# A change to a kernel

A Trainium2 kernel in Tile. Each change is traced through the code before it is run; then its result is given, and at the end why.

## The inputs

From the reference program:

~~~python
kernel_name = 'mk_xattn_ffn_d1_seqx_r8_0ba293'
~~~

The reference program's inputs, by name, type and shape:

~~~text
x: float32 [32, 64, 512]
ctx_4096: float32 [32, 64, 512]
L0_xattn_Wq: float32 [64, 64]
L0_xattn_bq: float32 [64]
L0_xattn_Wk: float32 [64, 64]
L0_xattn_bk: float32 [64]
L0_xattn_Wv: float32 [64, 64]
L0_xattn_bv: float32 [64]
L0_xattn_Wo: float32 [64, 64]
L0_xattn_bo: float32 [64]
L0_ffn_gate_w: int32 [512, 1792]
L0_ffn_gate_z: int32 [4, 1792]
L0_ffn_gate_s: float32 [4, 1792]
L0_ffn_up_w: int32 [512, 1792]
L0_ffn_up_z: int32 [4, 1792]
L0_ffn_up_s: float32 [4, 1792]
L0_ffn_down_w: int32 [1792, 512]
L0_ffn_down_z: int32 [14, 512]
L0_ffn_down_s: float32 [14, 512]
~~~

## The kernel

This version passes the check below.

~~~python
from contextlib import ExitStack
import concourse.bass as bass
import concourse.tile as tile
from concourse import mybir
from concourse.bass import ts
from concourse.masks import make_identity
from concourse._compat import with_exitstack
F32 = mybir.dt.float32
F32R = mybir.dt.float32r
I32 = mybir.dt.int32
U32 = mybir.dt.uint32
AF = mybir.ActivationFunctionType
ALU = mybir.AluOpType
AX = mybir.AxisListType
EPS = 1e-5
N_MAX = 4095.0
S_MIN, S_MAX = 2.0**-40, 2.0**40
@with_exitstack
def kernel_body(
    ctx: ExitStack,
    tc: tile.TileContext,
    x: bass.AP,
    ctx_4096: bass.AP,
    Wq: bass.AP,
    bq: bass.AP,
    Wk: bass.AP,
    bk: bass.AP,
    Wv: bass.AP,
    bv: bass.AP,
    Wo: bass.AP,
    bo: bass.AP,
    gate_w: bass.AP,
    gate_z: bass.AP,
    gate_s: bass.AP,
    up_w: bass.AP,
    up_z: bass.AP,
    up_s: bass.AP,
    down_w: bass.AP,
    down_z: bass.AP,
    down_s: bass.AP,
    out: bass.AP,
):
    nc = tc.nc
    B, D, L = x.shape
    I = gate_w.shape[1]
    P = 128
    NH, HD = 8, L // 8
    KT = L // P
    FC = I // P
    LC = L // P
    NPAIR = B // 2
    PB = 4
    NBLK = NPAIR // PB
    TB = PB * P
    LANES = 2
    SCALE = 1.0 / HD**0.5
    x_rows = x.rearrange("(n b) d l -> (b d) n l", b=2)
    c_rows = ctx_4096.rearrange("(n b) d l -> (b d) n l", b=2)
    o_rows = out.rearrange("(n b) d l -> (b d) n l", b=2)
    dram = ctx.enter_context(tc.tile_pool(name="dram", bufs=1, space=bass.MemoryType.DRAM))
    x1_dram = dram.tile([P, NPAIR, L], F32, name="x1_dram")
    nd_dram = dram.tile([P, FC, L], F32, name="nd_dram")
    keep = ctx.enter_context(tc.tile_pool(name="keep", bufs=1))
    flag = keep.tile([1, 1], I32, tag="flag", name="flag")
    ident = keep.tile([P, P], F32, tag="ident", name="ident")
    nhalf = keep.tile([P, 1], F32, tag="nhalf", name="nhalf")
    small = ctx.enter_context(tc.tile_pool(name="small", bufs=LANES))
    def layernorm(dst: bass.AP, src: bass.AP, name: str):
        st = small.tile([P, nc.vector.BN_STATS_DIM], F32, tag="st", name=f"st_{name}")
        mv = small.tile([P, nc.vector.BN_AGGR_DIM], F32, tag="mv", name=f"mv_{name}")
        rs = small.tile([P, 1], F32, tag="rs", name=f"rs_{name}")
        nc.vector.bn_stats(st, src)
        nc.vector.bn_aggr(mv, st)
        nc.vector.tensor_scalar(rs, mv[:, 1:2], EPS, None, ALU.add)
        nc.gpsimd.tensor_tensor(rs, rs, nhalf, ALU.pow)
        nc.vector.tensor_scalar(dst, src, mv[:, 0:1], rs, ALU.subtract, ALU.mult)
    with ExitStack() as fast:
        const = fast.enter_context(tc.tile_pool(name="const", bufs=1))
        rows = fast.enter_context(tc.tile_pool(name="rows", bufs=2))
        att = fast.enter_context(tc.tile_pool(name="att", bufs=LANES))
        blk = fast.enter_context(tc.tile_pool(name="blk", bufs=2))
        stage = fast.enter_context(tc.tile_pool(name="stage", bufs=4))
        hid = fast.enter_context(tc.tile_pool(name="hid", bufs=3))
        ps_gu = fast.enter_context(tc.tile_pool(name="ps_gu", bufs=4, space=bass.MemoryType.PSUM))
        ps_d = fast.enter_context(tc.tile_pool(name="ps_d", bufs=2, space=bass.MemoryType.PSUM))
        ps_at = fast.enter_context(tc.tile_pool(name="ps_at", bufs=2, space=bass.MemoryType.PSUM))
        xr, hTh, hTl = {}, {}, {}
        def load_rows(p: int):
            xr[p] = rows.tile([P, L], F32, tag="x", name=f"x_{p}", bufs=4)
            nc.sync.dma_start(xr[p], x_rows[:, p, :])
        for p in range(LANES):
            load_rows(p)
        make_identity(nc, ident)
        nc.gpsimd.memset(nhalf, -0.5)
        w_nat = att.tile([P, 4, P], F32, tag="eT", name="w_nat")
        nc.vector.memset(w_nat, 0.0)
        for i, w in enumerate((Wq, Wk, Wv, Wo)):
            for b in range(2):
                nc.scalar.dma_start(w_nat[ts(b, D), i, ts(b, D)], w)
        bqk = const.tile([P, 2, D], F32, tag="bqk", name="bqk")
        for i, bias in enumerate((bq, bk)):
            nc.scalar.dma_start(bqk[:, i, :], bias.partition_broadcast(P))
        bvo = const.tile([P, 2], F32, tag="bvo", name="bvo")
        for i, bias in enumerate((bv, bo)):
            for b in range(2):
                nc.scalar.dma_start(bvo[ts(b, D), i : i + 1], bias.unsqueeze(1))
        zf = const.tile([2 * KT, I], F32R, tag="zf", name="zf")
        zdf = const.tile([FC, L], F32R, tag="zdf", name="zdf")
        CW = 512
        wide = [(c, min(CW, I - c)) for c in range(0, I, CW)]
        for at, n in wide:
            zi = stage.tile([P, CW], U32, tag="w", name=f"zi_{at}").bitcast(I32)
            nc.scalar.dma_start(zi[0:KT, :n], gate_z[:, at : at + n])
            nc.scalar.dma_start(zi[KT : 2 * KT, :n], up_z[:, at : at + n])
            nc.scalar.copy(zf[:, at : at + n], zi[0 : 2 * KT, :n])
        zdi = stage.tile([P, CW], U32, tag="w", name="zdi").bitcast(I32)
        nc.scalar.dma_start(zdi[:FC, :], down_z)
        nc.scalar.copy(zdf, zdi[:FC, :])
        NS = KT * FC
        s_nat = const.tile([NS, 3, P], F32, tag="s_nat", name="s_nat")
        for m, s in enumerate((gate_s, up_s, down_s)):
            nc.scalar.dma_start(s_nat[:, m, :], s.rearrange("g (c p) -> (g c) p", p=P))
        pw = ps_gu.tile([P, 4, P], F32, tag="gu", name="pw")
        for i in range(4):
            nc.tensor.transpose(pw[:, i, :], w_nat[:, i, :], ident)
        w_bd = const.tile([P, 4, P], F32, tag="w_bd", name="w_bd")
        nc.vector.tensor_copy(w_bd, pw)
        WQ, WK, WV, WO = (w_bd[:, i, :] for i in range(4))
        kbds, vbds = [], []
        for i in range(LANES):
            k = const.tile([P, KT, 2, P], F32, tag=f"kbd{i}", name=f"kbd{i}")
            v = const.tile([P, KT, 2, P], F32, tag=f"vbd{i}", name=f"vbd{i}")
            nc.gpsimd.memset(k, 0.0)
            nc.gpsimd.memset(v, 0.0)
            kbds.append(k)
            vbds.append(v)
        pS = ps_gu.tile([P, 3, NS], F32, tag="gu", name="pS")
        for m in range(3):
            nc.tensor.transpose(pS[:, m, :], s_nat[:, m, :], ident[:NS, :NS])
        s_all = const.tile([P, 3, NS], F32, tag="s_all", name="s_all")
        s_inv = const.tile([P, 3, NS], F32, tag="s_inv", name="s_inv")
        s_q = const.tile([P, 3, NS], F32, tag="s_q", name="s_q")
        nc.vector.tensor_copy(s_all, pS)
        nc.vector.reciprocal(s_inv, s_all)
        nc.vector.tensor_copy(s_q, s_all)
        n = NS - FC
        nc.vector.tensor_tensor(
            s_q[:, 0:2, 0:n], s_all[:, 0:2, 0:n], s_inv[:, 0:2, FC:], ALU.mult
        )
        def gu_scale(m: int, g: int, f: int) -> bass.AP:
            return s_q[:, m, g * FC + f : g * FC + f + 1]
        def d_scale(f: int, l: int) -> bass.AP:
            return s_all[:, 2, f * LC + l : f * LC + l + 1]
        ng = const.tile([P, KT, I], F32R, tag="ng", name="ng")
        nu = const.tile([P, KT, I], F32R, tag="nu", name="nu")
        ident_r = const.tile([16, 16], F32R, tag="ident_r", name="ident_r")
        nc.vector.tensor_copy(ident_r, ident[0:16, 0:16])
        n_steps = 2 * KT * len(wide) + FC
        n_top = const.tile([P, n_steps], F32, tag="n_top", name="n_top")
        def integers(dst: bass.AP, w: bass.AP, z: bass.AP, r: int, n: int, idx: int, name: str):
            w_sb = stage.tile([P, CW], U32, tag="w", name=f"w_{name}")
            nc.sync.dma_start(w_sb[:, :n].bitcast(I32), w)
            pz = ps_at.tile([P, CW], F32, tag="at", name=f"pz_{name}")
            k = z.shape[0]
            nc.tensor.matmul(
                pz[:, :n], ident_r[0:k, r : r + 1].to_broadcast([k, P]), z, start=True, stop=True
            )
            nc.vector.tensor_tensor_reduce(
                dst,
                w_sb[:, :n],
                pz[:, :n],
                scale=1.0,
                scalar=0.0,
                op0=ALU.subtract,
                op1=ALU.max,
                accum_out=n_top[:, idx : idx + 1],
            )
        def weight_steps():
            idx = 0
            for at, n in wide:
                for g in range(KT):
                    for m, (dst, w) in enumerate(((ng, gate_w), (nu, up_w))):
                        c = slice(at, at + n)
                        integers(
                            dst[:, g, c], w[ts(g, P), c], zf[:, c], m * KT + g, n, idx, f"{m}_{g}_{at}"
                        )
                        idx += 1
                        yield
                for f in range(at // P, (at + n) // P):
                    nd = stage.tile([P, L], F32R, tag="nd", name=f"nd_{f}", bufs=2)
                    integers(nd, down_w[ts(f, P), :], zdf, f, L, idx, f"d_{f}")
                    nc.sync.dma_start(nd_dram[:, f, :], nd.bitcast(F32))
                    idx += 1
                    yield
        def attention(p: int):
            t, i = divmod(p, PB)
            lane = p % LANES
            kbd, vbd = kbds[lane], vbds[lane]
            ps, tag = (ps_gu, "gu") if t == 0 else (ps_at, "at")
            def bank(shape: list[int], name: str):
                return ps.tile(shape, F32, tag=tag, name=f"{name}_{p}")
            c_sb = att.tile([P, L], F32, tag="c", name=f"c_{p}")
            nc.sync.dma_start(c_sb, c_rows[:, p, :])
            if p + LANES < NPAIR:
                load_rows(p + LANES)
            xn = att.tile([P, L], F32, tag="xn", name=f"xn_{p}")
            layernorm(xn, xr[p], f"a{p}")
            yield
            qT = att.tile([P, KT, 2, D], F32, tag="qT", name=f"qT_{p}")
            pk = bank([P, KT, 2, D], "pk")
            for c in range(KT):
                nc.tensor.matmul(pk[:, c, :, :], c_sb[:, ts(c, P)], WK, start=True, stop=True)
            for h in range(2):
                nc.vector.tensor_tensor(
                    kbd[ts(h, HD), :, :, ts(h, HD)].rearrange("p c b d -> p (c b) d"),
                    pk[ts(h, HD), :, :, :].rearrange("p c b d -> p (c b) d"),
                    bqk[ts(h, HD), 1, :].unsqueeze(1).to_broadcast([HD, 2 * KT, D]),
                    ALU.add,
                )
            yield
            pq = bank([P, KT, 2, D], "pq")
            for c in range(KT):
                nc.tensor.matmul(pq[:, c, :, :], xn[:, ts(c, P)], WQ, start=True, stop=True)
            nc.vector.tensor_tensor(
                qT.rearrange("p c b d -> p (c b) d"),
                pq.rearrange("p c b d -> p (c b) d"),
                bqk[:, 0, :].unsqueeze(1).to_broadcast([P, 2 * KT, D]),
                ALU.add,
            )
            yield
            pv = bank([P, 2, KT, HD], "pv")
            c_heads = c_sb.rearrange("p (c h k) -> p c h k", h=2, k=HD)
            for b in range(2):
                for h in range(2):
                    nc.tensor.matmul(
                        pv[ts(h, D), b, :, :],
                        WV[:, ts(b, D)],
                        c_heads[:, :, h, :],
                        start=True,
                        stop=True,
                    )
            for h in range(2):
                nc.scalar.activation(
                    vbd[ts(h, D), :, :, ts(h, HD)].rearrange("p c b k -> p b c k"),
                    pv[ts(h, D), :, :, :],
                    AF.Identity,
                    bias=bvo[ts(h, D), 0:1],
                )
            yield
            pss = bank([P, NH, D], "pss")
            for c in range(KT):
                for b in range(2):
                    nc.tensor.matmul(
                        pss[ts(b, D), 2 * c : 2 * c + 2, :].rearrange("p h e -> p (h e)"),
                        qT[:, c, b, :],
                        kbd[:, c, b, :],
                        start=True,
                        stop=True,
                    )
            mx = small.tile([P, NH], F32, tag="mx", name=f"mx_{p}")
            sm = small.tile([P, NH], F32, tag="sm", name=f"sm_{p}")
            e_sb = att.tile([P, NH, D], F32, tag="e", name=f"e_{p}")
            nc.vector.tensor_reduce(mx, pss, AX.X, ALU.max)
            nc.vector.tensor_tensor(
                e_sb, pss, mx.unsqueeze(2).to_broadcast([P, NH, D]), ALU.subtract
            )
            nc.scalar.activation(e_sb, e_sb, AF.Exp, scale=SCALE)
            yield
            nc.vector.tensor_reduce(sm, e_sb, AX.X, ALU.add)
            nc.vector.reciprocal(sm, sm)
            nc.gpsimd.tensor_tensor(
                e_sb, e_sb, sm.unsqueeze(2).to_broadcast([P, NH, D]), ALU.mult
            )
            yield
            pe = bank([P, KT, P], "pe")
            e_2d = e_sb.rearrange("p h e -> p (h e)")
            for c in range(KT):
                nc.tensor.matmul(pe[:, c, :], e_2d[:, ts(c, P)], WO, start=True, stop=True)
            eT = att.tile([P, KT, P], F32, tag="eT", name=f"eT_{p}")
            nc.scalar.copy(eT, pe)
            yield
            po = bank([P, L], "po")
            for c in range(KT):
                for b in range(2):
                    nc.tensor.matmul(
                        po[ts(b, D), ts(c, P)],
                        eT[:, c, ts(b, D)],
                        vbd[:, c, b, :],
                        start=True,
                        stop=True,
                    )
            nc.vector.scalar_tensor_tensor(xr[p], po, bvo[:, 1:2], xr[p], ALU.add, ALU.add)
            nc.sync.dma_start(x1_dram[:, p, :], xr[p])
            xn2 = att.tile([P, L], F32, tag="xn", name=f"xn2_{p}")
            layernorm(xn2, xr[p], f"f{p}")
            yield
            ph = bank([P, KT, P], "ph")
            for c in range(KT):
                nc.tensor.transpose(ph[:, c, :], xn2[:, ts(c, P)], ident)
            hi, lo = hTh[t][:, :, ts(i, P)], hTl[t][:, :, ts(i, P)]
            nc.scalar.copy(hi, ph)
            nc.vector.tensor_tensor(lo, ph, hi.bitcast(F32), ALU.subtract)
        def attention_steps(t: int):
            hTh[t] = blk.tile([P, KT, TB], F32R, tag="hTh", name=f"hTh_{t}")
            hTl[t] = blk.tile([P, KT, TB], F32R, tag="hTl", name=f"hTl_{t}")
            waiting = [attention(p) for p in range(t * PB, (t + 1) * PB)]
            active = []
            while active or waiting:
                if not active:
                    active = [waiting.pop(0) for _ in range(LANES)]
                for g in list(active):
                    if next(g, g) is g:
                        active.remove(g)
                yield
        h_hi, h_lo, y_sb, nd_sb = {}, {}, {}, {}
        def scale_bank(engine, bank: bass.AP, by: bass.AP):
            if engine is nc.scalar:
                nc.scalar.activation(bank, bank, AF.Copy, scale=by)
            else:
                nc.vector.tensor_scalar(bank, bank, by, None, ALU.mult)
        def gate_up(t: int, f: int):
            hi, lo = hTh[t], hTl[t]
            name = f"{t}_{f}"
            pg = ps_gu.tile([P, TB], F32, tag="gu", name=f"pg_{name}")
            pu = ps_gu.tile([P, TB], F32, tag="gu", name=f"pu_{name}")
            for g in range(KT):
                for m, acc, w in ((0, pg, ng), (1, pu, nu)):
                    for half in (hi, lo):
                        nc.tensor.matmul(
                            acc,
                            w[:, g, ts(f, P)],
                            half[:, g, :],
                            start=(g == 0 and half is hi),
                            stop=(g == KT - 1 and half is lo),
                            skip_group_check=True,
                        )
                    by = gu_scale(m, g, f)
                    if g < KT - 1:
                        scale_bank(nc.vector if m and g == 0 and f % 2 else nc.scalar, acc, by)
                    elif m == 0:
                        g_sb = hid.tile([P, TB], F32, tag="g", name=f"g_{name}", bufs=2)
                        nc.scalar.activation(g_sb, acc, AF.Silu, scale=by)
                    else:
                        h_sb = hid.tile([P, TB], F32, tag="h", name=f"h_{name}", bufs=2)
                        nc.vector.scalar_tensor_tensor(h_sb, acc, by, g_sb, ALU.mult, ALU.mult)
                        hh = hid.tile([P, TB], F32R, tag="hh", name=f"hh_{name}")
                        hl = hid.tile([P, TB], F32R, tag="hl", name=f"hl_{name}")
                        nc.gpsimd.tensor_copy(hh, h_sb)
                        nc.gpsimd.tensor_tensor(hl, h_sb, hh.bitcast(F32), ALU.subtract)
                        h_hi[t, f], h_lo[t, f] = hh, hl
                yield
        def load_down(t: int, f: int):
            w = hid.tile([P, L], F32R, tag="wd", name=f"wd_{t}_{f}")
            nc.sync.dma_start(w.bitcast(F32), nd_dram[:, f, :])
            nd_sb[t, f] = w
        def down(t: int, f: int):
            for l in range(LC):
                if f == 0:
                    y_sb[t, l] = hid.tile([P, TB], F32, tag="y", name=f"y_{t}_{l}", bufs=2 * LC)
                y = y_sb[t, l]
                pd = ps_d.tile([P, TB], F32, tag="d", name=f"pd_{t}_{f}_{l}")
                w = nd_sb[t, f][:, ts(l, P)]
                nc.tensor.matmul(pd, w, h_hi[t, f], start=True, stop=False)
                nc.tensor.matmul(pd, w, h_lo[t, f], start=False, stop=True)
                by = d_scale(f, l)
                if f == 0:
                    nc.scalar.activation(y, pd, AF.Copy, scale=by)
                else:
                    nc.vector.scalar_tensor_tensor(y, pd, by, y, ALU.mult, ALU.add)
                yield
        def finish(t: int):
            for i in range(PB):
                p = t * PB + i
                r = rows.tile([P, L], F32, tag="r", name=f"r_{p}")
                nc.sync.dma_start(r, x1_dram[:, p, :])
                py = ps_at.tile([P, L], F32, tag="at", name=f"py_{p}")
                for l in range(LC):
                    nc.tensor.transpose(py[:, ts(l, P)], y_sb[t, l][:, ts(i, P)], ident)
                nc.vector.tensor_tensor(r, py, r, ALU.add)
                nc.sync.dma_start(o_rows[:, p, :], r)
                yield
        def advance(steps, n: int = 1):
            for _ in range(n):
                next(steps, None)
        def chain(*gens):
            for g in gens:
                yield from g
        weights = weight_steps()
        for i, _ in enumerate(attention_steps(0)):
            advance(weights, i % 2)
        def gu_chain(first: int):
            for n in range(first, NBLK * FC, 2):
                yield from gate_up(*divmod(n, FC))
        def d_chain():
            for n in range(NBLK * FC):
                yield from down(*divmod(n, FC))
        lanes = [gu_chain(0), gu_chain(1)]
        downs = d_chain()
        attend, finishing = iter(()), iter(())
        ROUNDS = 2 * FC
        LAG = 6
        AHEAD = 4
        done = object()
        for r in range(NBLK * ROUNDS + LAG):
            t, k = divmod(r, ROUNDS)
            if k == 0 and t + 1 < NBLK:
                attend = attention_steps(t + 1)
            if k == LAG and t > 0:
                finishing = finish(t - 1)
            n, odd = divmod(r - LAG + AHEAD, 2)
            if not odd and 0 <= n < NBLK * FC:
                load_down(*divmod(n, FC))
            next(lanes[0], done)
            if r >= 2:
                next(lanes[1], done)
            if r >= LAG:
                advance(downs, 2)
            advance(weights, 2)
            if k % 4 != 3:
                advance(attend)
            advance(finishing)
        for _ in finish(NBLK - 1):
            pass
        ok = const.tile([P, 4], F32, tag="ok", name="ok")
        s_abs = const.tile([P, 3 * NS], F32, tag="s_abs", name="s_abs")
        s_2d = s_all.rearrange("p m n -> p (m n)")
        nc.vector.tensor_scalar(s_abs, s_2d, -1.0, None, ALU.mult)
        nc.vector.tensor_tensor(s_abs, s_abs, s_2d, ALU.max)
        s_ok = const.tile([P, 3 * NS], F32, tag="s_ok", name="s_ok")
        nc.vector.tensor_scalar(s_ok, s_abs, S_MIN, None, ALU.is_ge)
        nc.vector.tensor_scalar(s_abs, s_abs, S_MAX, None, ALU.is_le)
        nc.vector.tensor_tensor(s_ok, s_ok, s_abs, ALU.mult)
        nc.vector.memset(ok, 1.0)
        nc.vector.tensor_reduce(ok[:, 0:1], s_ok, AX.X, ALU.min)
        top = const.tile([P, 1], F32, tag="top", name="top")
        nc.vector.tensor_reduce(top, n_top, AX.X, ALU.max)
        nc.vector.tensor_scalar(ok[:, 1:2], top, N_MAX, None, ALU.is_le)
        z_top = const.tile([2 * KT, 2], F32, tag="z_top", name="z_top")
        nc.vector.tensor_reduce(z_top[:, 0:1], zf.bitcast(F32), AX.X, ALU.max, apply_absolute_value=True)
        nc.vector.tensor_scalar(ok[: 2 * KT, 2:3], z_top[:, 0:1], N_MAX, None, ALU.is_le)
        zd_top = const.tile([FC, 1], F32, tag="zd_top", name="zd_top")
        nc.vector.tensor_reduce(zd_top, zdf.bitcast(F32), AX.X, ALU.max, apply_absolute_value=True)
        nc.vector.tensor_scalar(ok[:FC, 3:4], zd_top, N_MAX, None, ALU.is_le)
        nc.vector.tensor_reduce(top, ok, AX.X, ALU.min)
        ones = const.tile([P, 1], F32, tag="ones", name="ones")
        nc.vector.memset(ones, 1.0)
        p_ok = ps_at.tile([1, 1], F32, tag="at", name="p_ok")
        nc.tensor.matmul(p_ok, top, ones, start=True, stop=True)
        nc.vector.tensor_scalar(flag, p_ok, float(P), None, ALU.not_equal)
    with tc.If(nc.values_load(flag, min_val=0, max_val=1) != 0), ExitStack() as slow:
        const = slow.enter_context(tc.tile_pool(name="f_const", bufs=1))
        work = slow.enter_context(tc.tile_pool(name="f_work", bufs=2))
        ps = slow.enter_context(
            tc.tile_pool(name="f_ps", bufs=2, space=bass.MemoryType.PSUM)
        )
        wg = const.tile([P, KT, I], F32, tag="wg", name="f_wg")
        wu = const.tile([P, KT, I], F32, tag="wu", name="f_wu")
        wd = const.tile([P, FC, L], F32, tag="wd", name="f_wd")
        def dequantise(dst: bass.AP, w: bass.AP, z: bass.AP, s: bass.AP, n: int, name: str):
            w_sb = work.tile([P, CW], I32, tag="w", name=f"f_w_{name}")
            z_sb = work.tile([P, CW], I32, tag="z", name=f"f_z_{name}")
            s_sb = work.tile([P, CW], F32, tag="s", name=f"f_s_{name}")
            nc.sync.dma_start(w_sb[:, :n], w)
            nc.sync.dma_start(z_sb[:, :n], z.partition_broadcast(P))
            nc.sync.dma_start(s_sb[:, :n], s.partition_broadcast(P))
            nc.vector.tensor_tensor(dst, w_sb[:, :n], z_sb[:, :n], ALU.subtract)
            nc.vector.tensor_tensor(dst, dst, s_sb[:, :n], ALU.mult)
        for at, n in wide:
            c = slice(at, at + n)
            for g in range(KT):
                dequantise(wg[:, g, c], gate_w[ts(g, P), c], gate_z[g, c], gate_s[g, c], n, f"g{g}{at}")
                dequantise(wu[:, g, c], up_w[ts(g, P), c], up_z[g, c], up_s[g, c], n, f"u{g}{at}")
        for f in range(FC):
            dequantise(wd[:, f, :], down_w[ts(f, P), :], down_z[f, :], down_s[f, :], L, f"d{f}")
        for p in range(NPAIR):
            xp = work.tile([P, L], F32, tag="x", name=f"f_x_{p}")
            nc.sync.dma_start(xp, x1_dram[:, p, :])
            xn = work.tile([P, L], F32, tag="xn", name=f"f_xn_{p}")
            layernorm(xn, xp, f"s{p}")
            ph = ps.tile([P, KT, P], F32, tag="ph", name=f"f_ph_{p}")
            for c in range(KT):
                nc.tensor.transpose(ph[:, c, :], xn[:, ts(c, P)], ident)
            hT = work.tile([P, KT, P], F32, tag="hT", name=f"f_hT_{p}")
            nc.scalar.copy(hT, ph)
            h_sb = work.tile([P, FC, P], F32, tag="h", name=f"f_h_{p}")
            for f in range(FC):
                pg = ps.tile([P, 2, P], F32, tag="gu", name=f"f_gu_{p}_{f}")
                for m, w in enumerate((wg, wu)):
                    for k in range(KT):
                        nc.tensor.matmul(
                            pg[:, m, :], w[:, k, ts(f, P)], hT[:, k, :], start=(k == 0), stop=(k == KT - 1)
                        )
                g_sb = work.tile([P, P], F32, tag="g", name=f"f_g_{p}_{f}")
                nc.scalar.activation(g_sb, pg[:, 0, :], AF.Silu)
                nc.vector.tensor_tensor(h_sb[:, f, :], g_sb, pg[:, 1, :], ALU.mult)
            pd = ps.tile([P, L], F32, tag="pd", name=f"f_pd_{p}")
            for f in range(FC):
                nc.tensor.matmul(pd, h_sb[:, f, :], wd[:, f, :], start=(f == 0), stop=(f == FC - 1))
            nc.vector.tensor_tensor(xp, pd, xp, ALU.add)
            nc.sync.dma_start(o_rows[:, p, :], xp)
_INS = [
    "x",
    "ctx_4096",
    "L0_xattn_Wq",
    "L0_xattn_bq",
    "L0_xattn_Wk",
    "L0_xattn_bk",
    "L0_xattn_Wv",
    "L0_xattn_bv",
    "L0_xattn_Wo",
    "L0_xattn_bo",
    "L0_ffn_gate_w",
    "L0_ffn_gate_z",
    "L0_ffn_gate_s",
    "L0_ffn_up_w",
    "L0_ffn_up_z",
    "L0_ffn_up_s",
    "L0_ffn_down_w",
    "L0_ffn_down_z",
    "L0_ffn_down_s",
]
_OUTS = [((32, 64, 512), "float32")]
def kernel(**inputs):
    import numpy as _np
    import concourse.bacc as _bacc
    import concourse.tile as _tile
    from concourse import mybir as _mybir
    from concourse.bass_utils import run_bass_kernel_spmd as _run
    nc = _bacc.Bacc("TRN2", target_bir_lowering=False, num_devices=1)
    arrays, args = {}, []
    for name in _INS:
        a = _np.ascontiguousarray(inputs[name])
        arrays[f"in_{name}_dram"] = a
        args.append(
            nc.dram_tensor(
                f"in_{name}_dram", a.shape, _mybir.dt.from_np(a.dtype), kind="ExternalInput"
            ).ap()
        )
    for i, (shape, dtype) in enumerate(_OUTS):
        dt = _mybir.dt.from_np(_np.dtype(dtype))
        args.append(nc.dram_tensor(f"out_{i}_dram", shape, dt, kind="ExternalOutput").ap())
    with _tile.TileContext(nc) as tc:
        kernel_body(tc, *args)
    r = _run(nc, [arrays], core_ids=[0])
    got = tuple(r.results[0][f"out_{i}_dram"] for i in range(len(_OUTS)))
    return got[0]
~~~

## The check

Each version is built for the chip and then run in the instruction-level simulator with its race detector on. The run must end, and the outputs must be finite and agree with the reference within bounds. A version can fail by a data race, a semaphore race, a deadlock, NaN or inf, wrong values, a read of memory that it has not written, or a refusal by the build. The simulator fills memory that was never written with NaN and refuses most reads of bytes that still belong to an earlier tile. Tile gives a tile its slot at its first write; tiles of one tag take their slots in the order in which the code first writes them, while other ready work may be reordered; a deadlock over slots is found when the kernel is built.

## Change 1, to the kernel above

~~~diff
--- before.py
+++ after.py
@@ -126,14 +126,6 @@
         w_bd = const.tile([P, 4, P], F32, tag="w_bd", name="w_bd")
         nc.vector.tensor_copy(w_bd, pw)
         WQ, WK, WV, WO = (w_bd[:, i, :] for i in range(4))
-        kbds, vbds = [], []
-        for i in range(LANES):
-            k = const.tile([P, KT, 2, P], F32, tag=f"kbd{i}", name=f"kbd{i}")
-            v = const.tile([P, KT, 2, P], F32, tag=f"vbd{i}", name=f"vbd{i}")
-            nc.gpsimd.memset(k, 0.0)
-            nc.gpsimd.memset(v, 0.0)
-            kbds.append(k)
-            vbds.append(v)
         pS = ps_gu.tile([P, 3, NS], F32, tag="gu", name="pS")
         for m in range(3):
             nc.tensor.transpose(pS[:, m, :], s_nat[:, m, :], ident[:NS, :NS])
@@ -194,8 +186,6 @@
                     yield
         def attention(p: int):
             t, i = divmod(p, PB)
-            lane = p % LANES
-            kbd, vbd = kbds[lane], vbds[lane]
             ps, tag = (ps_gu, "gu") if t == 0 else (ps_at, "at")
             def bank(shape: list[int], name: str):
                 return ps.tile(shape, F32, tag=tag, name=f"{name}_{p}")
@@ -206,64 +196,57 @@
             xn = att.tile([P, L], F32, tag="xn", name=f"xn_{p}")
             layernorm(xn, xr[p], f"a{p}")
             yield
+            kT = att.tile([P, KT, 2, D], F32, tag="kT", name=f"kT_{p}")
             qT = att.tile([P, KT, 2, D], F32, tag="qT", name=f"qT_{p}")
-            pk = bank([P, KT, 2, D], "pk")
-            for c in range(KT):
-                nc.tensor.matmul(pk[:, c, :, :], c_sb[:, ts(c, P)], WK, start=True, stop=True)
-            for h in range(2):
+            v = att.tile([P, 2, KT, HD], F32, tag="v", name=f"v_{p}")
+            for dst, src, w, qk, nm in ((kT, c_sb, WK, 1, "pk"), (qT, xn, WQ, 0, "pq")):
+                pp = bank([P, KT, 2, D], nm)
+                for c in range(KT):
+                    nc.tensor.matmul(pp[:, c, :, :], src[:, ts(c, P)], w, start=True, stop=True)
                 nc.vector.tensor_tensor(
-                    kbd[ts(h, HD), :, :, ts(h, HD)].rearrange("p c b d -> p (c b) d"),
-                    pk[ts(h, HD), :, :, :].rearrange("p c b d -> p (c b) d"),
-                    bqk[ts(h, HD), 1, :].unsqueeze(1).to_broadcast([HD, 2 * KT, D]),
+                    dst.rearrange("p c b d -> p (c b) d"),
+                    pp.rearrange("p c b d -> p (c b) d"),
+                    bqk[:, qk, :].unsqueeze(1).to_broadcast([P, 2 * KT, D]),
                     ALU.add,
                 )
-            yield
-            pq = bank([P, KT, 2, D], "pq")
-            for c in range(KT):
-                nc.tensor.matmul(pq[:, c, :, :], xn[:, ts(c, P)], WQ, start=True, stop=True)
-            nc.vector.tensor_tensor(
-                qT.rearrange("p c b d -> p (c b) d"),
-                pq.rearrange("p c b d -> p (c b) d"),
-                bqk[:, 0, :].unsqueeze(1).to_broadcast([P, 2 * KT, D]),
-                ALU.add,
-            )
-            yield
-            pv = bank([P, 2, KT, HD], "pv")
+                yield
             c_heads = c_sb.rearrange("p (c h k) -> p c h k", h=2, k=HD)
-            for b in range(2):
-                for h in range(2):
+            pv = [bank([P, KT, HD], f"pv{b}") for b in range(2)]
+            for h in range(2):
+                for b in range(2):
                     nc.tensor.matmul(
-                        pv[ts(h, D), b, :, :],
-                        WV[:, ts(b, D)],
-                        c_heads[:, :, h, :],
+                        pv[b][ts(h, D), :, :],
+                        WV[ts(b, D), ts(b, D)],
+                        c_heads[ts(b, D), :, h, :],
                         start=True,
                         stop=True,
                     )
-            for h in range(2):
-                nc.scalar.activation(
-                    vbd[ts(h, D), :, :, ts(h, HD)].rearrange("p c b k -> p b c k"),
-                    pv[ts(h, D), :, :, :],
-                    AF.Identity,
-                    bias=bvo[ts(h, D), 0:1],
-                )
+            for b in range(2):
+                nc.scalar.activation(v[:, b, :, :], pv[b], AF.Identity, bias=bvo[:, 0:1])
             yield
-            pss = bank([P, NH, D], "pss")
+            pss = [bank([P, KT, D], f"ps{h}") for h in range(2)]
             for c in range(KT):
                 for b in range(2):
-                    nc.tensor.matmul(
-                        pss[ts(b, D), 2 * c : 2 * c + 2, :].rearrange("p h e -> p (h e)"),
-                        qT[:, c, b, :],
-                        kbd[:, c, b, :],
-                        start=True,
-                        stop=True,
-                    )
-            mx = small.tile([P, NH], F32, tag="mx", name=f"mx_{p}")
+                    for h in range(2):
+                        nc.tensor.matmul(
+                            pss[h][ts(b, D), c, :],
+                            qT[ts(h, HD), c, b, :],
+                            kT[ts(h, HD), c, b, :],
+                            start=True,
+                            stop=True,
+                        )
+            mx = small.tile([P, 2, KT], F32, tag="mx", name=f"mx_{p}")
             sm = small.tile([P, NH], F32, tag="sm", name=f"sm_{p}")
             e_sb = att.tile([P, NH, D], F32, tag="e", name=f"e_{p}")
-            nc.vector.tensor_reduce(mx, pss, AX.X, ALU.max)
-            nc.vector.tensor_tensor(
-                e_sb, pss, mx.unsqueeze(2).to_broadcast([P, NH, D]), ALU.subtract
-            )
+            e_heads = e_sb.rearrange("p (c h) e -> p c h e", h=2)
+            for h in range(2):
+                nc.vector.tensor_reduce(mx[:, h, :], pss[h], AX.X, ALU.max)
+                nc.vector.tensor_tensor(
+                    e_heads[:, :, h, :],
+                    pss[h],
+                    mx[:, h, :].unsqueeze(2).to_broadcast([P, KT, D]),
+                    ALU.subtract,
+                )
             nc.scalar.activation(e_sb, e_sb, AF.Exp, scale=SCALE)
             yield
             nc.vector.tensor_reduce(sm, e_sb, AX.X, ALU.add)
@@ -279,17 +262,21 @@
             eT = att.tile([P, KT, P], F32, tag="eT", name=f"eT_{p}")
             nc.scalar.copy(eT, pe)
             yield
-            po = bank([P, L], "po")
+            po = [bank([P, KT, HD], f"po{h}") for h in range(2)]
+            x_heads = xr[p].rearrange("p (c h k) -> p c h k", h=2, k=HD)
             for c in range(KT):
                 for b in range(2):
-                    nc.tensor.matmul(
-                        po[ts(b, D), ts(c, P)],
-                        eT[:, c, ts(b, D)],
-                        vbd[:, c, b, :],
-                        start=True,
-                        stop=True,
-                    )
-            nc.vector.scalar_tensor_tensor(xr[p], po, bvo[:, 1:2], xr[p], ALU.add, ALU.add)
+                    for h in range(2):
+                        nc.tensor.matmul(
+                            po[h][ts(b, D), c, :],
+                            eT[ts(h, D), c, ts(b, D)],
+                            v[ts(h, D), b, c, :],
+                            start=True,
+                            stop=True,
+                        )
+            for h in range(2):
+                x_h = x_heads[:, :, h, :]
+                nc.vector.scalar_tensor_tensor(x_h, po[h], bvo[:, 1:2], x_h, ALU.add, ALU.add)
             nc.sync.dma_start(x1_dram[:, p, :], xr[p])
             xn2 = att.tile([P, L], F32, tag="xn", name=f"xn2_{p}")
             layernorm(xn2, xr[p], f"f{p}")
~~~

### Trace

**Step 1. The hunks.** Sizes: B=32, D=64, L=512, P=128, HD=64, KT=4, NPAIR=16, PB=4.
- Hunk 1 removes `kbd0/1` and `vbd0/1` (const pool) and their four GpSimd memsets.
- Hunk 2 removes the lane lookup of `kbd, vbd`.
- Hunk 3a adds SBUF tags `kT` [128,4,2,64] and `v` [128,2,4,64] in `att` (bufs 2), and merges K and Q into one loop with one yield each.
- Hunk 3b splits `pv` into two PSUM tiles [128,4,64], with 64-row matmuls indexed by b.
- Hunk 3c splits `pss` into two tiles by h, makes `mx` [128,2,4], and writes `e_sb` through `e_heads`.
- Hunk 4 splits `po` into two tiles by h, with the residual added through `x_heads`.

**Step 2. Removed blocks.** Does anything still read zero padding? `kT` is written whole by one `tensor_tensor` and `v` by two activations, `v[:, b, :, :]` for b=0,1, all before their first reads. No use of `kbd` or `vbd` remains. The memsets ordered only later writes of those tiles, so no wait that matters leaves with them. `w_nat` keeps its own memset.

**Step 3. SBUF.** Removed: 4 tiles × 4·2·128·4 B = 16 KiB per partition. Added: `kT` 2 KiB × 2 and `v` 2 KiB × 2 = 8 KiB. `mx` is still 8 floats. The total shrinks.

**Step 4. K and Q.** `pp[:, c]` = `src[:, ts(c,P)]`ᵀ·W, giving partition l within chunk c and free (b, d'). This is the old `pk`/`pq` computation. Partition l = h·64+k, so head 2c+h lies on partitions `ts(h, HD)`. Bias index 1 goes with `kT` and 0 with `qT`, as before. The yield count is also unchanged: one after K, one after Q.

**Step 5. V.** `WV[ts(b,D), ts(b,D)]` is the diagonal block and `c_heads[ts(b,D), :, h, :]` is batch b's rows. The old form contracted over 128 rows, with the other batch's rows of `WV[:, ts(b,D)]` zero, so the sum is equal.
- b=1, h=0: both operands start at partition 64 and the output starts at 0. The Trainium skill, "TensorE: Matmul & The Clock Gate", requires the row position to match the operands' start and the column position the output's start. Both hold here, at 0 or 64.
- Each `pv[b]` is 256 fp32 = 1 KiB, padded to one bank, and h=0,1 cover all 128 partitions.
- `bvo[:, 0:1]` holds bv on both halves, and partition h·64+e needs bv[e]. This matches.

**Step 6. Row tiles in one bank.** The Trainium skill, "PSUM — Partial Sum Buffer", forbids different row tiles writing one bank at the same time. Does any tile mix them?

| Tile | Operand rows | Output partitions |
|---|---|---|
| `pv[b]` | `ts(b,D)` only | by h |
| `pss[h]` | `ts(h,HD)` only | by b |
| `po[h]` | `ts(h,D)` only | by b |

Each tile has one row tile, and the two tiles of a pair are live together, so they sit in separate banks. A slot may pass from a row-0 tile to a row-64 tile, but only after its release, which waits for the ScalarE or VectorE reader, and that reader waited for the matmuls. All matmuls have `start=True, stop=True`. A later start clears bits but not data, and nothing accumulates in these tiles.

**Step 7. Scores and softmax.** For c=1, b=1, h=0, `pss[0][64:128, 1, :]` = q(head 2, batch 1)ᵀ·k(head 2, batch 1). The old code placed this at head index 2c+h = 2, and `e_heads[:, 1, 0, :]` is `e_sb[:, 2, :]`. The loops fill all (c,b) of each tile, and h=0,1 fill all of `e_sb` before the Exp. `mx[:, h, :]` [128,4] comes from reducing [128,4,64] over X. Each VectorE op has one PSUM tensor input. The reduce-then-subtract dependency goes through tile `mx`, which Tile tracks.

**Step 8. Output.** `pe[:, c]` has partition (h,e) and free (b,d'). For c=3, b=0, h=1, `eT[64:128, 3, 0:64]` against `v[64:128, 0, 3, :]` gives `po[1][0:64, 3, :]`, which holds columns 3·128+64+k. `x_heads[:, 3, 1, :]` names those same columns. The in-place `scalar_tensor_tensor` has identical input and output patterns, and its SBUF inputs start at partition 0. The two h passes cover all 512 columns before the `x1_dram` store.

**Step 9. PSUM slots, tag `at`, bufs 2 (t ≥ 1).** A step now needs both slots at once. Can that deadlock?
- First writes within a step run `pv0` then `pv1`, `ps0` then `ps1`, `po0` then `po1`.
- Both tiles are read within the same step, before its `yield`.
- For p=4 and p=5, `pv0_4` and `pv1_4` take slots 0 and 1, and the two activations free them. `pv0_5` and `pv1_5` follow.
- If `ps0_5` gets a slot while `ps1_4` is still held, `ps1_5` waits on `ps1_4`'s reader. That reader needs only lane 4's own matmuls and `e_4`.

No earlier `at` tile is held across a yield. `pz` is read inside `integers`, `py` inside its `finish` step, and `pe` and `ph` inside theirs. An earlier tile's reader therefore depends only on work written earlier in the code, and no later tile can take a slot first. The same holds for p=14,15, for `finish(3)` and for `p_ok`.

**Step 10. Tag `gu`, bufs 4 (t = 0).** `attention_steps(0)` finishes in its own loop before any `gate_up`, whose `pg` and `pu` are held across yields. Two lanes need at most four tiles. `pw` and `pS` are released by their copies. No cycle arises.

**Step 11. SBUF slots `kT` and `v`.** Two lanes run at a time, and the next pair starts only when `active` is empty. `kT_6` reuses a slot after the score matmuls of p=4 or 5, and `v_6` after their `po` matmuls, all earlier in the code. `mx` is consumed within its step. During the V step, `pv0_6`'s reader waits for a `v` slot whose last readers are the previous pair's `po` matmuls. Those need `at` slots, but their tiles are first written before `pv0_6`, so they already hold them.

**Step 12. Forecast.** No fault was found. The values match the old block-diagonal form term for term, minus zero products. The riskiest new access is the pair of 64-row matmuls from partitions 0 and 64 running side by side. It is closed by `pv = [bank([P, KT, HD], f"pv{b}") ...]`, `pss = [bank(...) for h ...]` and `po = [bank(...) for h ...]`, which give each row tile its own bank. Next in risk is the use of both `at` slots at once, closed by reading both tiles before the `yield`. The version is expected to pass.

Verdict before the run: it passes the check (chance of passing: 85 in 100).

### Result

The version passed the check.

## Why change 1 passed

A near version read memory that it had not written, or went out of bounds:

~~~text
RuntimeError: Attempt to read data for sbuf tensor hTh_0_170 (id: 30) accessed memory that's partially uninitialized
~~~

From that version to this one:

~~~diff
--- before.py
+++ after.py
@@ -200,5 +200,5 @@
             qT = att.tile([P, KT, 2, D], F32, tag="qT", name=f"qT_{p}")
             v = att.tile([P, 2, KT, HD], F32, tag="v", name=f"v_{p}")
-            for dst, src, w, i, nm in ((kT, c_sb, WK, 1, "pk"), (qT, xn, WQ, 0, "pq")):
+            for dst, src, w, qk, nm in ((kT, c_sb, WK, 1, "pk"), (qT, xn, WQ, 0, "pq")):
                 pp = bank([P, KT, 2, D], nm)
                 for c in range(KT):
@@ -207,5 +207,5 @@
                     dst.rearrange("p c b d -> p (c b) d"),
                     pp.rearrange("p c b d -> p (c b) d"),
-                    bqk[:, i, :].unsqueeze(1).to_broadcast([P, 2 * KT, D]),
+                    bqk[:, qk, :].unsqueeze(1).to_broadcast([P, 2 * KT, D]),
                     ALU.add,
                 )
~~~

The most fragile place was a Python name. `attention` binds `t, i = divmod(p, PB)` at its top and uses `i` again only at its end, in `hi, lo = hTh[t][:, :, ts(i, P)], hTl[t][:, :, ts(i, P)]`. The new K/Q loop sits between the two in the same scope. The rule comes from the code: a `for` target stays bound after the loop.

The near version used `i` as the bias index, which takes 1 and then 0. All four pairs of a block then wrote columns 0 to 127 of the 512 in `hTh` and `hTl`, and 384 columns stayed unwritten. `gate_up` reads `half[:, g, :]` whole, `hi` first, which fits the message naming `hTh_0_170`. The message names no instruction, and the reader is likely the first matmul into `pg`. A chip would read stale bytes there (not run).

The passing version names the index `qk` in both the loop header and `bqk[:, qk, :]`. The biases are the same, `i` keeps 0 to 3, and the four pairs cover every column. The kernel before the change wrote the indices as the literals `bqk[ts(h, HD), 1, :]` and `bqk[:, 0, :]`, so `i` was never rebound.

The per-tile PSUM banks keep row tiles apart, as the Trainium skill, "PSUM — Partial Sum Buffer", requires. The simulator pass does not show chip behaviour.

The trace in hindsight. Steps 6 and 9 carried the forecast: one row tile per PSUM tile, and both `at` tiles read before the `yield`. The run settles that the build finds no slot deadlock. No step checked that the new loop names leave `i` intact for `ts(i, P)`, which is where the near version broke. Step 4 passed over `qk` as a bias index alone.

Two statements are false. Step 2 says the memsets "ordered only later writes of those tiles", but the old score and `po` matmuls also read the zeroed blocks through `kbd[:, c, b, :]` and `vbd[:, c, b, :]`. Those reads leave with the tiles, so no needed wait is lost. Step 9 says the reader of `ps1_4` "needs only lane 4's own matmuls and `e_4`", but `tensor_reduce(mx[:, h, :], pss[h], ...)` also needs `mx_4`. Step 11 notes that `mx` is consumed within its step, so the conclusion stands. The 16 KiB removed, the 8 KiB added and the column 3·128+64+k all recount correctly.

To carry over. When a change adds a `for` loop inside a kernel function, check each loop target against names bound earlier in that function and used after the loop, above all indices that pick which slice of a shared tile is written.
